# A change to a kernel

A Trainium2 kernel in Tile for eight cores. Each change is traced through the code before it is run; then its result is given, and at the end why.

## The inputs

From the reference program:

~~~python
kernel_name = 'mk_decoder_preln_d1_seqx_r4_b06325'
~~~

The reference program's inputs, by name, type and shape, before any split over the cores:

~~~text
x: bfloat16 [2, 512, 1024]
ctx_4096: bfloat16 [2, 1024, 1024]
L0_attn_Wq: bfloat16 [1024, 1024]
L0_attn_Wk: bfloat16 [1024, 1024]
L0_attn_Wv: bfloat16 [1024, 1024]
L0_attn_Wo: bfloat16 [1024, 1024]
L0_xattn_x1_scale: bfloat16 [1]
L0_xattn_x1_zp: bfloat16 [1]
L0_xattn_x2_scale: bfloat16 [1]
L0_xattn_x2_zp: bfloat16 [1]
L0_ffn_gate_w: bfloat16 [2752, 1024]
L0_ffn_up_w: bfloat16 [2752, 1024]
L0_ffn_down_w: bfloat16 [1024, 2752]
L0_ffn_gate_a: bfloat16 [16, 1024]
L0_ffn_gate_b: bfloat16 [2752, 16]
L0_ffn_up_a: bfloat16 [16, 1024]
L0_ffn_up_b: bfloat16 [2752, 16]
L0_ffn_down_a: bfloat16 [16, 2752]
L0_ffn_down_b: bfloat16 [1024, 16]
~~~

## The kernel

This version passes the check below.

~~~python
import math
import numpy as np
import concourse.bass as bass
import concourse.tile as tile
from concourse import mybir
F32 = mybir.dt.float32
BF = mybir.dt.bfloat16
U8 = mybir.dt.uint8
ALU = mybir.AluOpType
ACTF = mybir.ActivationFunctionType
AX = mybir.AxisListType
GROUPS = [list(range(8))]
EPS = 1e-5
SCALE = 1.0 / math.sqrt(32.0)
HT = [(128 * t, 128) for t in range(9)] + [(1152, 96), (1248, 128)]
def input_shard_spec():
    hg = ("core_b", "hbm")
    return {
        "x": ("core_a", None, None),
        "ctx_4096": ("core_a", None, None),
        "L0_attn_Wq": (hg, None),
        "L0_attn_Wk": (hg, None),
        "L0_attn_Wv": (hg, None),
        "L0_ffn_gate_w": ("hbm", None),
        "L0_ffn_up_w": ("hbm", None),
        "L0_ffn_down_w": (None, "hbm"),
        "L0_ffn_gate_b": ("hbm", None),
        "L0_ffn_up_b": ("hbm", None),
        "L0_ffn_down_a": (None, "hbm"),
    }
def _tables():
    inv = 1.0 / 10000.0 ** (np.arange(0, 32, 2, dtype=np.float64) / 32)
    fr = np.arange(512, dtype=np.float64)[:, None] * inv[None, :]
    emb = np.concatenate([fr, fr], axis=-1)
    cos = np.tile(np.cos(emb).T, (4, 1)).astype(np.float32)
    sin = np.tile(np.sin(emb).T, (4, 1)).astype(np.float32)
    rotT = np.zeros((128, 128), np.float32)
    for h in range(4):
        for j in range(16):
            rotT[32 * h + 16 + j, 32 * h + j] = -1.0
            rotT[32 * h + j, 32 * h + 16 + j] = 1.0
    return (
        np.concatenate([cos, sin], axis=1),
        np.concatenate([rotT, np.eye(128, dtype=np.float32)], axis=1).astype(mybir.dt.np(BF)),
    )
def kernel(tc, ins, outs):
    nc = tc.nc
    out = outs[0]
    x, ctx = ins["x"], ins["ctx_4096"]
    cs_np, ri_np = _tables()
    cs_tab = nc.inline_tensor(cs_np, name="cs_tab")
    ri_tab = nc.inline_tensor(ri_np, name="ri_tab")
    pid_sp = nc.sync.partition_id()
    pid_v = nc.vector.partition_id()
    with (
        tc.sbuf_pool(name="keep", bufs=1) as keep,
        tc.sbuf_pool(name="small", bufs=1) as small,
    ):
        woT = keep.tile([128, 8, 1024], BF, name="woT")
        cq = keep.tile([128, 8, 1024], BF, name="cq")
        gT = keep.tile([128, 8, 1376], BF, name="gT")
        uT = keep.tile([128, 8, 1376], BF, name="uT")
        dT = keep.tile([128, 11, 1024], BF, name="dT")
        aT = keep.tile([128, 8, 128], BF, name="aT")
        daT = keep.tile([128, 11, 128], BF, name="daT")
        bT = keep.tile([128, 1376], BF, name="bT")
        dbT = keep.tile([128, 1024], BF, name="dbT")
        tabs = keep.tile([128, 1024], F32, name="tabs")
        ri = keep.tile([128, 256], BF, name="ri")
        rotT, ident = ri[:, 0:128], ri[:, 128:256]
        ones = keep.tile([128, 32], BF, name="ones")
        epst = keep.tile([128, 1], F32, name="epst")
        xown = keep.tile([128, 1024], BF, name="xown")
        qsc = keep.tile([128, 4], F32, name="qsc")
        qscb = keep.tile([128, 4], BF, name="qscb")
        att = tc.sbuf_pool(name="att", bufs=1)
        with (
            att as ap,
            tc.psum_pool(name="ps1", bufs=2) as ps,
            tc.psum_pool(name="psacc", bufs=1) as psacc,
        ):
            xr = ap.tile([128, 4, 1024], BF, name="xr")
            xnT = ap.tile([128, 8, 512], BF, name="xnT")
            wT = {n: ap.tile([128, 8, 256], BF, name="w" + n) for n in "qkv"}
            nc.scalar.preload_act_table_set("natural_log_exp_and_others")
            for t in range(4):
                nc.sync.dma_start(out=xr[:, t, :], in_=x[0, 128 * t : 128 * t + 128, :])
            nc.gpsimd.dma_start(out=ri[:], in_=ri_tab[:, :])
            nc.gpsimd.dma_start(out=tabs[:], in_=cs_tab[:, :])
            for n, lo in (("q", 0), ("k", 0), ("v", None), ("q", 128), ("k", 128)):
                w = ins["L0_attn_W" + n]
                if lo is None:
                    nc.sync.dma_start_transpose(out=wT[n][:], in_=w[:, :])
                else:
                    nc.sync.dma_start_transpose(
                        out=wT[n][:, :, lo : lo + 128], in_=w[lo : lo + 128, :]
                    )
            nc.vector.memset(ones[:], 1.0)
            nc.vector.memset(epst[:], EPS)
            gbn = ap.tile([128, 11, 128], BF, name="gbn")
            dbn = ap.tile([128, 8, 128], BF, name="dbn")
            nc.gpsimd.memset(gbn[:].bitcast(F32), 0.0)
            nc.gpsimd.memset(dbn[:].bitcast(F32), 0.0)
            nc.gpsimd.memset(aT[:].bitcast(F32), 0.0)
            nc.gpsimd.memset(daT[:].bitcast(F32), 0.0)
            for i, n in enumerate(("x1_scale", "x1_zp", "x2_scale", "x2_zp")):
                nc.gpsimd.dma_start(
                    out=qscb[:, i : i + 1],
                    in_=ins["L0_xattn_" + n][None, :].broadcast_to([128, 1]),
                )
            cr = ap.tile([128, 8, 1024], BF, name="cr")
            for t in range(4):
                nc.sync.dma_start(
                    out=cr[:, 2 * t : 2 * t + 2, :],
                    in_=ctx[0, 256 * t : 256 * t + 256, :].rearrange("(c p) f -> p c f", p=128),
                )
            nc.sync.dma_start(out=xown[:], in_=x[0, bass.ds((pid_sp % 4) * 128, 128), :])
            nc.sync.dma_start_transpose(out=woT[:], in_=ins["L0_attn_Wo"][:, :])
            gw, uw, dw = (ins[f"L0_ffn_{n}_w"] for n in ("gate", "up", "down"))
            WCH = ((0, 384), (384, 768), (768, 1152), (1152, 1376))
            def load_gu(lo, hi):
                nc.sync.dma_start_transpose(out=gT[:, :, lo:hi], in_=gw[lo:hi, :])
                nc.sync.dma_start_transpose(out=uT[:, :, lo:hi], in_=uw[lo:hi, :])
            load_gu(*WCH[0])
            for off, n in ((0, "gate"), (32, "up")):
                b = ins[f"L0_ffn_{n}_b"]
                nc.gpsimd.dma_start(
                    out=gbn[:, 0:9, off : off + 16],
                    in_=b[0:1152, :].rearrange("(t p) r -> p t r", p=128),
                )
                nc.gpsimd.dma_start(out=gbn[0:96, 9, off : off + 16], in_=b[1152:1248, :])
                nc.gpsimd.dma_start(out=gbn[:, 10, off : off + 16], in_=b[1248:1376, :])
            nc.gpsimd.dma_start(
                out=dbn[:, :, 0:16], in_=ins["L0_ffn_down_b"].rearrange("(t p) r -> p t r", p=128)
            )
            cos, sin = tabs[:, 0:512], tabs[:, 512:1024]
            st = ap.tile([128, 4, 2, 6], F32, name="st")
            mv = ap.tile([128, 4, 2], F32, name="mv")
            rs = ap.tile([128, 4], F32, name="rs")
            nm = ap.tile([128, 4], F32, name="nm")
            for t in range(4):
                for c in range(2):
                    nc.vector.bn_stats(st[:, t, c, :], xr[:, t, 512 * c : 512 * c + 512])
                nc.vector.bn_aggr(mv[:, t, :], st[:, t, :, :])
                nc.scalar.activation(rs[:, t : t + 1], mv[:, t, 1:2], ACTF.Ln, bias=epst[:])
                nc.scalar.activation(rs[:, t : t + 1], rs[:, t : t + 1], ACTF.Exp, scale=-0.5)
                nc.vector.scalar_tensor_tensor(
                    nm[:, t : t + 1], mv[:, t, 0:1], -1.0, rs[:, t : t + 1], op0=ALU.mult, op1=ALU.mult
                )
                xn = ap.tile([128, 1024], BF, name="xn", bufs=2)
                nc.scalar.activation(
                    xn[:], xr[:, t, :], ACTF.Identity, bias=nm[:, t : t + 1], scale=rs[:, t : t + 1]
                )
                tp = ps.tile([128, 8, 128], BF, name="tp", tag="a")
                for k in range(8):
                    nc.tensor.transpose(tp[:, k, :], xn[:, 128 * k : 128 * k + 128], ident)
                nc.vector.tensor_copy(xnT[:, :, 128 * t : 128 * t + 128], tp[:])
            qk = {}
            v = ap.tile([128, 4, 256], BF, name="v")
            def proj(n, g):
                p = ps.tile([128, 512], F32, name="pqk", tag="a")
                def mm(k0, k1):
                    for k in range(k0, k1):
                        nc.tensor.matmul(
                            p[:], lhsT=wT[n][:, k, 128 * g : 128 * g + 128], rhs=xnT[:, k, :],
                            start=(k == 0), stop=(k == 7),
                        )
                def fin():
                    raw = ap.tile([128, 512], BF, name="raw", bufs=2)
                    nc.scalar.copy(raw[:], p[:])
                    r = ps.tile([128, 512], F32, name="prot", tag="a")
                    nc.tensor.matmul(r[:], lhsT=rotT, rhs=raw[:], start=True, stop=True)
                    t1 = ap.tile([128, 512], BF, name="t1", bufs=2)
                    t2 = ap.tile([128, 512], BF, name="t2", bufs=2)
                    nc.vector.tensor_tensor(t1[:], p[:], cos, op=ALU.mult)
                    nc.vector.tensor_tensor(t2[:], r[:], sin, op=ALU.mult)
                    o = ap.tile([128, 512], BF, name=f"o{n}{g}")
                    nc.vector.tensor_tensor(o[:], t1[:], t2[:], op=ALU.add)
                    qk[n, g] = o
                return [lambda: mm(0, 4), lambda: (mm(4, 8), fin())]
            def vproj(t):
                p = ps.tile([128, 256], F32, name="pv", tag="a")
                for k in range(8):
                    nc.tensor.matmul(
                        p[:], lhsT=xnT[:, k, 128 * t : 128 * t + 128], rhs=wT["v"][:, k, :],
                        start=(k == 0), stop=(k == 7),
                    )
                nc.vector.tensor_copy(v[:, t, :], p[:])
            send = keep.tile([128, 8, 2, 128], BF, name="send")
            es, acc = {}, {}
            def score(g, kc, half):
                if half == 0:
                    es[g, kc] = ap.tile([128, 4, 512], BF, name="es", bufs=3)
                s = ps.tile([128, 2, 512], F32, name="s", tag="s")
                for j in range(2):
                    h = 2 * half + j
                    nc.tensor.matmul(
                        s[:, j, :],
                        lhsT=qk["k", g][32 * h : 32 * h + 32, 128 * kc : 128 * kc + 128],
                        rhs=qk["q", g][32 * h : 32 * h + 32, :],
                        start=True, stop=True,
                    )
                nc.scalar.activation(
                    es[g, kc][:, 2 * half : 2 * half + 2, :], s[:], ACTF.Exp, scale=SCALE
                )
            def weigh(g, kc):
                if kc == 0:
                    acc[g] = (
                        psacc.tile([128, 512], F32, name="av"),
                        psacc.tile([128, 512], F32, name="den"),
                    )
                av, den = acc[g]
                for h in range(4):
                    nc.tensor.matmul(
                        av[32 * h : 32 * h + 32, :],
                        lhsT=v[:, kc, 128 * g + 32 * h : 128 * g + 32 * h + 32],
                        rhs=es[g, kc][:, h, :], start=(kc == 0), stop=(kc == 3),
                    )
                for h in range(4):
                    nc.tensor.matmul(
                        den[32 * h : 32 * h + 32, :], lhsT=ones[:, 0:32],
                        rhs=es[g, kc][:, h, :], start=(kc == 0), stop=(kc == 3),
                    )
                if kc == 3:
                    rden = ap.tile([128, 512], F32, name="rden", bufs=2)
                    nc.scalar.activation(rden[:], den[:], ACTF.Ln)
                    nc.scalar.activation(rden[:], rden[:], ACTF.Exp, scale=-1.0)
                    for b in range(2):
                        nc.vector.tensor_tensor(
                            send[:, 4 * b : 4 * b + 4, g, :],
                            av[:].rearrange("p (s t) -> p s t", s=4),
                            rden[:].rearrange("p (s t) -> p s t", s=4), op=ALU.mult,
                        )
            for f in proj("q", 0) + proj("k", 0):
                f()
            steps = [(g, kc, half) for g in range(2) for kc in range(4) for half in range(2)]
            fill = {1: [lambda t=t: vproj(t) for t in range(4)]}
            pq = {}
            def lazy(n, i):
                if n not in pq:
                    pq[n] = proj(n, 1)
                pq[n][i]()
            fill[3] = [lambda: lazy("q", 0)]
            fill[4] = [lambda: lazy("q", 1)]
            fill[5] = [lambda: lazy("k", 0)]
            fill[6] = [lambda: lazy("k", 1)]
            for i, st_ in enumerate(steps):
                score(*st_)
                for f in fill.get(i, ()):
                    f()
                if i >= 3 and i % 2 == 1:
                    weigh(*steps[i - 2][:2])
            weigh(1, 3)
            for t0 in range(0, 11, 8):
                p = ps.tile([128, 8, 128], BF, name="pb", tag="a")
                for t in range(t0, min(11, t0 + 8)):
                    lo, n = HT[t]
                    nc.tensor.transpose(p[:, t - t0, 0:n], gbn[0:n, t, :], ident[0:n, 0:n])
                if t0 == 0:
                    nc.vector.tensor_copy(bT[:, 0:1024], p[:].rearrange("p t f -> p (t f)"))
                else:
                    nc.vector.tensor_copy(bT[:, 1024:1152], p[:, 0, :])
                    nc.vector.tensor_copy(bT[:, 1152:1248], p[:, 1, 0:96])
                    nc.vector.tensor_copy(bT[:, 1248:1376], p[:, 2, :])
            p = ps.tile([128, 8, 128], BF, name="pdb", tag="a")
            for t in range(8):
                nc.tensor.transpose(p[:, t, :], dbn[:, t, :], ident)
            nc.vector.tensor_copy(dbT[:], p[:].rearrange("p t f -> p (t f)"))
            nc.vector.tensor_copy(qsc[:], qscb[:])
            inv = keep.tile([128, 2], F32, name="inv")
            nc.vector.reciprocal(inv[:, 0:1], qsc[:, 0:1])
            nc.vector.reciprocal(inv[:, 1:2], qsc[:, 2:3])
            nz = keep.tile([128, 2], F32, name="nz")
            nc.vector.tensor_scalar(nz[:, 0:1], qsc[:, 1:2], -1.0, None, op0=ALU.mult)
            nc.vector.tensor_scalar(nz[:, 1:2], qsc[:, 3:4], -1.0, None, op0=ALU.mult)
            ss = keep.tile([128, 1], F32, name="ss")
            nc.vector.tensor_tensor(ss[:], qsc[:, 0:1], qsc[:, 2:3], op=ALU.mult)
            for t in range(8):
                u = ap.tile([128, 1024], U8, name="cu", bufs=2)
                nc.gpsimd.tensor_scalar(u[:], cr[:, t, :], inv[:, 1:2], qsc[:, 3:4], op0=ALU.mult, op1=ALU.add)
                nc.gpsimd.tensor_scalar(cq[:, t, :], u[:], 1.0, nz[:, 1:2], op0=ALU.mult, op1=ALU.add)
        with (
            tc.sbuf_pool(name="mid", bufs=1) as mp,
            tc.psum_pool(name="ps2", bufs=2) as ps,
        ):
            recv = keep.tile([128, 8, 256], BF, name="recv")
            with tc.collective(replica_groups=GROUPS, shared_outs=[recv[:]], sems=1) as cc:
                (sem,) = cc.sems
                n = cc.remote_dma_broadcast_einops(
                    recv[:], send[:].rearrange("p s g t -> p s (g t)"), remote_sem=sem,
                    rearrange="R p S f -> S p R f",
                )
                cc.wait_inc(sem, n, acquire=[recv[:]])
            at = mp.tile([128, 1024], BF, name="at")
            nc.vector.tensor_copy(
                at[:], recv[:].rearrange("p r f -> p (r f)")[:, bass.ds((pid_v // 4) * 1024, 1024)]
            )
            nc.sync.dma_start_transpose(out=aT[:, :, 0:16], in_=ins["L0_ffn_gate_a"][:, :])
            nc.sync.dma_start_transpose(out=aT[:, :, 32:48], in_=ins["L0_ffn_up_a"][:, :])
            for ch in WCH[1:]:
                load_gu(*ch)
            x1 = mp.tile([128, 1024], F32, name="x1")
            x2 = mp.tile([128, 1024], F32, name="x2")
            st2 = mp.tile([128, 2, 2, 6], F32, name="st2")
            mv2 = mp.tile([128, 2, 2], F32, name="mv2")
            rs2 = mp.tile([128, 2], F32, name="rs2")
            def norm(i, src):
                for c in range(2):
                    nc.vector.bn_stats(st2[:, i, c, :], src[:, 512 * c : 512 * c + 512])
                nc.vector.bn_aggr(mv2[:, i, :], st2[:, i, :, :])
                nc.scalar.activation(rs2[:, i : i + 1], mv2[:, i, 1:2], ACTF.Ln, bias=epst[:])
                nc.scalar.activation(rs2[:, i : i + 1], rs2[:, i : i + 1], ACTF.Exp, scale=-0.5)
            for c in range(2):
                p = ps.tile([128, 512], F32, name="pm", tag="a")
                for k in range(8):
                    nc.tensor.matmul(
                        p[:], lhsT=at[:, 128 * k : 128 * k + 128], rhs=woT[:, k, 512 * c : 512 * c + 512],
                        start=(k == 0), stop=(k == 7),
                    )
                nc.vector.tensor_tensor(
                    x1[:, 512 * c : 512 * c + 512], p[:], xown[:, 512 * c : 512 * c + 512], op=ALU.add
                )
            norm(0, x1)
            q1 = mp.tile([128, 1024], BF, name="q1")
            rsi = mp.tile([128, 1], F32, name="rsi")
            nc.vector.tensor_tensor(rsi[:], rs2[:, 0:1], inv[:, 0:1], op=ALU.mult)
            bi = mp.tile([128, 1], F32, name="bi")
            nc.vector.scalar_tensor_tensor(
                bi[:], mv2[:, 0, 0:1], rsi[:], qsc[:, 1:2], op0=ALU.mult, op1=ALU.subtract
            )
            nc.vector.tensor_scalar(bi[:], bi[:], -1.0, None, op0=ALU.mult)
            f = mp.tile([128, 1024], U8, name="f")
            nc.vector.tensor_scalar(f[:], x1[:], rsi[:], bi[:], op0=ALU.mult, op1=ALU.add)
            nc.vector.tensor_scalar(q1[:], f[:], 1.0, nz[:, 0:1], op0=ALU.mult, op1=ALU.add)
            def transposed(src, dst):
                p = ps.tile([128, 8, 128], BF, name="ptr", tag="a")
                for k in range(8):
                    nc.tensor.transpose(p[:, k, :], src[:, 128 * k : 128 * k + 128], ident)
                nc.vector.tensor_copy(dst, p[:])
            q1T = mp.tile([128, 8, 128], BF, name="q1T")
            transposed(q1, q1T[:])
            for c in range(2):
                p = ps.tile([128, 512], F32, name="pm", tag="a")
                for k in range(8):
                    nc.tensor.matmul(
                        p[:], lhsT=q1T[:, k, :], rhs=cq[:, k, 512 * c : 512 * c + 512],
                        start=(k == 0), stop=(k == 7),
                    )
                nc.vector.scalar_tensor_tensor(
                    x2[:, 512 * c : 512 * c + 512], p[:], ss[:], x1[:, 512 * c : 512 * c + 512],
                    op0=ALU.mult, op1=ALU.add,
                )
            norm(1, x2)
            h = mp.tile([128, 1024], BF, name="h")
            nc.vector.tensor_scalar(
                h[:], x2[:], mv2[:, 1, 0:1], rs2[:, 1:2], op0=ALU.subtract, op1=ALU.mult
            )
            hT = mp.tile([128, 8, 128], BF, name="hT")
            nc.scalar.preload_act_table(ACTF.Silu)
            transposed(h, hT[:])
            hall = mp.tile([128, 8, 1024], BF, name="hall")
            with tc.collective(replica_groups=GROUPS, shared_outs=[hall[:]], sems=1) as cc:
                (sem,) = cc.sems
                n = cc.remote_dma_broadcast_einops(
                    hall[:], hT[:].rearrange("p k t -> p (k t)"), remote_sem=sem, repeat="R p f -> S p R f",
                )
                cc.wait_inc(sem, n, acquire=[hall[:]])
            mate = (pid_v // 2) * 2 + (1 - (pid_v % 2))
            hT2 = mp.tile([128, 8, 128], BF, name="hT2")
            nc.vector.tensor_copy(
                hT2[:].rearrange("p k t -> p (k t)"),
                hall[:].rearrange("p r f -> p (r f)")[:, bass.ds(mate * 1024, 1024)],
            )
            nc.sync.dma_start_transpose(out=daT[:, 0:10, 0:16], in_=ins["L0_ffn_down_a"][:, 0:1280])
            nc.sync.dma_start_transpose(out=daT[:, 10:11, 0:16], in_=ins["L0_ffn_down_a"][:, 1248:1376])
            nc.sync.dma_start_transpose(out=dT[:, 0:10, :], in_=dw[:, 0:1280])
            nc.sync.dma_start_transpose(out=dT[:, 10:11, :], in_=dw[:, 1248:1376])
            def gate_up(hx, name):
                hid = mp.tile([128, 11, 128], BF, name="hid" + name)
                tp = ps.tile([128, 128], F32, name="tlp", tag="a")
                for k in range(8):
                    nc.tensor.matmul(tp[:], lhsT=aT[:, k, :], rhs=hx[:, k, :], start=(k == 0), stop=(k == 7))
                tl = mp.tile([128, 2, 128], BF, name="tl" + name)
                nc.vector.memset(tl[:], 0.0)
                nc.vector.tensor_copy(tl[0:16, 0, :], tp[0:16, :])
                nc.vector.tensor_copy(tl[32:48, 1, :], tp[32:48, :])
                for t0 in range(0, 11, 4):
                    tiles = HT[t0 : t0 + 4]
                    gp = ps.tile([128, 4, 128], F32, name="gp", tag="g")
                    up = ps.tile([128, 4, 128], F32, name="up", tag="u")
                    for i, (lo, m) in enumerate(tiles):
                        for w, p, r0 in ((gT, gp, 0), (uT, up, 1)):
                            for k in range(8):
                                nc.tensor.matmul(
                                    p[0:m, i, :], lhsT=w[:, k, lo : lo + m], rhs=hx[:, k, :],
                                    start=(k == 0), stop=False,
                                )
                            nc.tensor.matmul(
                                p[0:m, i, :], lhsT=bT[:, lo : lo + m], rhs=tl[:, r0, :],
                                start=False, stop=True,
                            )
                    sg = mp.tile([128, 4, 128], F32, name="sg", bufs=2)
                    full = [(0, len(tiles), 128)] if t0 < 8 else [(0, 1, 128), (1, 2, 96), (2, 3, 128)]
                    for a, b, m in full:
                        nc.scalar.activation(sg[0:m, a:b, :], gp[0:m, a:b, :], ACTF.Silu)
                        nc.vector.tensor_tensor(
                            hid[0:m, t0 + a : t0 + b, :], up[0:m, a:b, :], sg[0:m, a:b, :], op=ALU.mult
                        )
                return hid
            hid_o = gate_up(hT, "o")
            hid_m = gate_up(hT2, "m")
            def down(hid, name, width, done):
                tp = ps.tile([128, 128], F32, name="dlp", tag="a")
                for t, (lo, m) in enumerate(HT):
                    nc.tensor.matmul(tp[:], lhsT=daT[0:m, t, :], rhs=hid[0:m, t, :], start=(t == 0), stop=(t == 10))
                dl = mp.tile([128, 128], BF, name="dl" + name)
                nc.vector.tensor_copy(dl[:], tp[:])
                for c in range(1024 // width):
                    sl = slice(width * c, width * c + width)
                    p = ps.tile([128, width], F32, name="pd", tag="d")
                    for t, (lo, m) in enumerate(HT):
                        nc.tensor.matmul(
                            p[:], lhsT=hid[0:m, t, :], rhs=dT[0:m, t, sl], start=(t == 0), stop=False,
                        )
                    nc.tensor.matmul(p[:], lhsT=dl[:], rhs=dbT[:, sl], start=False, stop=True)
                    done(c, sl, p)
            pall = [mp.tile([128, 8, 512], BF, name=f"pall{c}") for c in range(2)]
            yall = [mp.tile([128, 8, 256], BF, name=f"yall{c}") for c in range(4)]
            with tc.collective(
                replica_groups=GROUPS, shared_outs=[t[:] for t in pall + yall], sems=6
            ) as cc:
                def mate_done(c, sl, p):
                    part = mp.tile([128, 512], BF, name=f"part{c}")
                    nc.scalar.copy(part[:], p[:])
                    n = cc.remote_dma_broadcast_einops(
                        pall[c][:], part[:], remote_sem=cc.sems[c], repeat="R p f -> S p R f",
                    )
                    cc.wait_inc(cc.sems[c], n, acquire=[pall[c][:]])
                    nc.vector.tensor_tensor(
                        x2[:, sl], x2[:, sl],
                        pall[c][:].rearrange("p r f -> p (r f)")[:, bass.ds(mate * 512, 512)],
                        op=ALU.add,
                    )
                down(hid_m, "m", 512, mate_done)
                def own_done(c, sl, p):
                    y = mp.tile([128, 256], BF, name=f"y{c}")
                    nc.vector.tensor_tensor(y[:], p[:], x2[:, sl], op=ALU.add)
                    n = cc.remote_dma_broadcast_einops(
                        yall[c][:], y[:], remote_sem=cc.sems[2 + c], repeat="R p f -> S p R f",
                    )
                    cc.wait_inc(cc.sems[2 + c], n, acquire=[yall[c][:]])
                    nc.sync.dma_start(
                        out=out.rearrange("b (s p) f -> p (b s) f", p=128)[:, :, sl], in_=yall[c][:]
                    )
                down(hid_o, "o", 256, own_done)
~~~

## The check

Each version is built for the chip and then run in the instruction-level simulator with its race detector on. The run must end, and the outputs must be finite and agree with the reference within bounds. A version can fail by a data race, a semaphore race, a deadlock, NaN or inf, wrong values, a read of memory that it has not written, or a refusal by the build. The simulator fills memory that was never written with NaN and refuses most reads of bytes that still belong to an earlier tile. Tile gives a tile its slot at its first write; tiles of one tag take their slots in the order in which the code first writes them, while other ready work may be reordered; a deadlock over slots is found when the kernel is built.

## Change 1, to the kernel above

~~~diff
--- before.py
+++ after.py
@@ -50,11 +50,11 @@
     cs_np, ri_np = _tables()
     cs_tab = nc.inline_tensor(cs_np, name="cs_tab")
     ri_tab = nc.inline_tensor(ri_np, name="ri_tab")
-    pid_sp = nc.sync.partition_id()
+    ENG = mybir.EngineType
     pid_v = nc.vector.partition_id()
     with (
         tc.sbuf_pool(name="keep", bufs=1) as keep,
-        tc.sbuf_pool(name="small", bufs=1) as small,
+        tc.manual_schedule(engines={ENG.PE, ENG.Activation, ENG.SP}),
     ):
         woT = keep.tile([128, 8, 1024], BF, name="woT")
         cq = keep.tile([128, 8, 1024], BF, name="cq")
@@ -65,7 +65,6 @@
         daT = keep.tile([128, 11, 128], BF, name="daT")
         bT = keep.tile([128, 1376], BF, name="bT")
         dbT = keep.tile([128, 1024], BF, name="dbT")
-        tabs = keep.tile([128, 1024], F32, name="tabs")
         ri = keep.tile([128, 256], BF, name="ri")
         rotT, ident = ri[:, 0:128], ri[:, 128:256]
         ones = keep.tile([128, 32], BF, name="ones")
@@ -79,6 +78,7 @@
             tc.psum_pool(name="ps1", bufs=2) as ps,
             tc.psum_pool(name="psacc", bufs=1) as psacc,
         ):
+            tabs = ap.tile([128, 1024], F32, name="tabs")
             xr = ap.tile([128, 4, 1024], BF, name="xr")
             xnT = ap.tile([128, 8, 512], BF, name="xnT")
             wT = {n: ap.tile([128, 8, 256], BF, name="w" + n) for n in "qkv"}
@@ -86,8 +86,10 @@
             for t in range(4):
                 nc.sync.dma_start(out=xr[:, t, :], in_=x[0, 128 * t : 128 * t + 128, :])
             nc.gpsimd.dma_start(out=ri[:], in_=ri_tab[:, :])
-            nc.gpsimd.dma_start(out=tabs[:], in_=cs_tab[:, :])
-            for n, lo in (("q", 0), ("k", 0), ("v", None), ("q", 128), ("k", 128)):
+            for n, lo in (("q", 0), ("k", 0), ("t", 0), ("v", None), ("q", 128), ("k", 128)):
+                if n == "t":
+                    nc.sync.dma_start(out=tabs[:], in_=cs_tab[:, :])
+                    continue
                 w = ins["L0_attn_W" + n]
                 if lo is None:
                     nc.sync.dma_start_transpose(out=wT[n][:], in_=w[:, :])
@@ -97,8 +99,8 @@
                     )
             nc.vector.memset(ones[:], 1.0)
             nc.vector.memset(epst[:], EPS)
-            gbn = ap.tile([128, 11, 128], BF, name="gbn")
-            dbn = ap.tile([128, 8, 128], BF, name="dbn")
+            gbn = keep.tile([128, 11, 128], BF, name="gbn")
+            dbn = keep.tile([128, 8, 128], BF, name="dbn")
             nc.gpsimd.memset(gbn[:].bitcast(F32), 0.0)
             nc.gpsimd.memset(dbn[:].bitcast(F32), 0.0)
             nc.gpsimd.memset(aT[:].bitcast(F32), 0.0)
@@ -108,12 +110,12 @@
                     out=qscb[:, i : i + 1],
                     in_=ins["L0_xattn_" + n][None, :].broadcast_to([128, 1]),
                 )
-            cr = ap.tile([128, 8, 1024], BF, name="cr")
             for t in range(4):
                 nc.sync.dma_start(
-                    out=cr[:, 2 * t : 2 * t + 2, :],
+                    out=cq[:, 2 * t : 2 * t + 2, :],
                     in_=ctx[0, 256 * t : 256 * t + 256, :].rearrange("(c p) f -> p c f", p=128),
                 )
+            pid_sp = nc.sync.partition_id()
             nc.sync.dma_start(out=xown[:], in_=x[0, bass.ds((pid_sp % 4) * 128, 128), :])
             nc.sync.dma_start_transpose(out=woT[:], in_=ins["L0_attn_Wo"][:, :])
             gw, uw, dw = (ins[f"L0_ffn_{n}_w"] for n in ("gate", "up", "down"))
@@ -137,26 +139,43 @@
             st = ap.tile([128, 4, 2, 6], F32, name="st")
             mv = ap.tile([128, 4, 2], F32, name="mv")
             rs = ap.tile([128, 4], F32, name="rs")
-            nm = ap.tile([128, 4], F32, name="nm")
-            for t in range(4):
+            qk = {}
+            v = ap.tile([128, 4, 256], BF, name="v")
+            def ln1(t):
                 for c in range(2):
                     nc.vector.bn_stats(st[:, t, c, :], xr[:, t, 512 * c : 512 * c + 512])
                 nc.vector.bn_aggr(mv[:, t, :], st[:, t, :, :])
                 nc.scalar.activation(rs[:, t : t + 1], mv[:, t, 1:2], ACTF.Ln, bias=epst[:])
                 nc.scalar.activation(rs[:, t : t + 1], rs[:, t : t + 1], ACTF.Exp, scale=-0.5)
-                nc.vector.scalar_tensor_tensor(
-                    nm[:, t : t + 1], mv[:, t, 0:1], -1.0, rs[:, t : t + 1], op0=ALU.mult, op1=ALU.mult
-                )
                 xn = ap.tile([128, 1024], BF, name="xn", bufs=2)
-                nc.scalar.activation(
-                    xn[:], xr[:, t, :], ACTF.Identity, bias=nm[:, t : t + 1], scale=rs[:, t : t + 1]
-                )
+                nc.vector.tensor_scalar(
+                    xn[:], xr[:, t, :], mv[:, t, 0:1], rs[:, t : t + 1], op0=ALU.subtract, op1=ALU.mult
+                )
+                return xn
+            def flip(t, xn):
                 tp = ps.tile([128, 8, 128], BF, name="tp", tag="a")
                 for k in range(8):
                     nc.tensor.transpose(tp[:, k, :], xn[:, 128 * k : 128 * k + 128], ident)
-                nc.vector.tensor_copy(xnT[:, :, 128 * t : 128 * t + 128], tp[:])
-            qk = {}
-            v = ap.tile([128, 4, 256], BF, name="v")
+                nc.scalar.copy(xnT[:, :, 128 * t : 128 * t + 128], tp[:])
+            qk0 = ps.tile([128, 2, 512], F32, name="qk0", tag="s")
+            def proj0(t):
+                for i, n in enumerate("qk"):
+                    for k in range(8):
+                        nc.tensor.matmul(
+                            qk0[:, i, 128 * t : 128 * t + 128], lhsT=wT[n][:, k, 0:128],
+                            rhs=xnT[:, k, 128 * t : 128 * t + 128], start=(k == 0), stop=(k == 7),
+                        )
+            def fin(n, g, p, r):
+                raw = ap.tile([128, 512], BF, name="raw", bufs=2)
+                nc.scalar.copy(raw[:], p)
+                nc.tensor.matmul(r, lhsT=rotT, rhs=raw[:], start=True, stop=True)
+                t1 = ap.tile([128, 512], BF, name="t1", bufs=2)
+                t2 = ap.tile([128, 512], BF, name="t2", bufs=2)
+                nc.vector.tensor_tensor(t1[:], p, cos, op=ALU.mult)
+                nc.vector.tensor_tensor(t2[:], r, sin, op=ALU.mult)
+                o = ap.tile([128, 512], BF, name=f"o{n}{g}")
+                nc.vector.tensor_tensor(o[:], t1[:], t2[:], op=ALU.add)
+                qk[n, g] = o
             def proj(n, g):
                 p = ps.tile([128, 512], F32, name="pqk", tag="a")
                 def mm(k0, k1):
@@ -165,19 +184,11 @@
                             p[:], lhsT=wT[n][:, k, 128 * g : 128 * g + 128], rhs=xnT[:, k, :],
                             start=(k == 0), stop=(k == 7),
                         )
-                def fin():
-                    raw = ap.tile([128, 512], BF, name="raw", bufs=2)
-                    nc.scalar.copy(raw[:], p[:])
+                def last():
+                    mm(4, 8)
                     r = ps.tile([128, 512], F32, name="prot", tag="a")
-                    nc.tensor.matmul(r[:], lhsT=rotT, rhs=raw[:], start=True, stop=True)
-                    t1 = ap.tile([128, 512], BF, name="t1", bufs=2)
-                    t2 = ap.tile([128, 512], BF, name="t2", bufs=2)
-                    nc.vector.tensor_tensor(t1[:], p[:], cos, op=ALU.mult)
-                    nc.vector.tensor_tensor(t2[:], r[:], sin, op=ALU.mult)
-                    o = ap.tile([128, 512], BF, name=f"o{n}{g}")
-                    nc.vector.tensor_tensor(o[:], t1[:], t2[:], op=ALU.add)
-                    qk[n, g] = o
-                return [lambda: mm(0, 4), lambda: (mm(4, 8), fin())]
+                    fin(n, g, p[:], r[:])
+                return [lambda: mm(0, 4), last]
             def vproj(t):
                 p = ps.tile([128, 256], F32, name="pv", tag="a")
                 for k in range(8):
@@ -186,6 +197,16 @@
                         start=(k == 0), stop=(k == 7),
                     )
                 nc.vector.tensor_copy(v[:, t, :], p[:])
+            flip(0, ln1(0))
+            for t in range(1, 4):
+                flip(t, ln1(t))
+                proj0(t - 1)
+            proj0(3)
+            rot0 = ps.tile([128, 2, 512], F32, name="rot0", tag="s")
+            fin("q", 0, qk0[:, 0, :], rot0[:, 0, :])
+            fin("k", 0, qk0[:, 1, :], rot0[:, 1, :])
+            vproj(0)
+            vproj(1)
             send = keep.tile([128, 8, 2, 128], BF, name="send")
             es, acc = {}, {}
             def score(g, kc, half):
@@ -231,10 +252,8 @@
                             av[:].rearrange("p (s t) -> p s t", s=4),
                             rden[:].rearrange("p (s t) -> p s t", s=4), op=ALU.mult,
                         )
-            for f in proj("q", 0) + proj("k", 0):
-                f()
             steps = [(g, kc, half) for g in range(2) for kc in range(4) for half in range(2)]
-            fill = {1: [lambda t=t: vproj(t) for t in range(4)]}
+            fill = {0: [lambda: vproj(2)], 1: [lambda: vproj(3)]}
             pq = {}
             def lazy(n, i):
                 if n not in pq:
@@ -251,21 +270,6 @@
                 if i >= 3 and i % 2 == 1:
                     weigh(*steps[i - 2][:2])
             weigh(1, 3)
-            for t0 in range(0, 11, 8):
-                p = ps.tile([128, 8, 128], BF, name="pb", tag="a")
-                for t in range(t0, min(11, t0 + 8)):
-                    lo, n = HT[t]
-                    nc.tensor.transpose(p[:, t - t0, 0:n], gbn[0:n, t, :], ident[0:n, 0:n])
-                if t0 == 0:
-                    nc.vector.tensor_copy(bT[:, 0:1024], p[:].rearrange("p t f -> p (t f)"))
-                else:
-                    nc.vector.tensor_copy(bT[:, 1024:1152], p[:, 0, :])
-                    nc.vector.tensor_copy(bT[:, 1152:1248], p[:, 1, 0:96])
-                    nc.vector.tensor_copy(bT[:, 1248:1376], p[:, 2, :])
-            p = ps.tile([128, 8, 128], BF, name="pdb", tag="a")
-            for t in range(8):
-                nc.tensor.transpose(p[:, t, :], dbn[:, t, :], ident)
-            nc.vector.tensor_copy(dbT[:], p[:].rearrange("p t f -> p (t f)"))
             nc.vector.tensor_copy(qsc[:], qscb[:])
             inv = keep.tile([128, 2], F32, name="inv")
             nc.vector.reciprocal(inv[:, 0:1], qsc[:, 0:1])
@@ -277,7 +281,7 @@
             nc.vector.tensor_tensor(ss[:], qsc[:, 0:1], qsc[:, 2:3], op=ALU.mult)
             for t in range(8):
                 u = ap.tile([128, 1024], U8, name="cu", bufs=2)
-                nc.gpsimd.tensor_scalar(u[:], cr[:, t, :], inv[:, 1:2], qsc[:, 3:4], op0=ALU.mult, op1=ALU.add)
+                nc.gpsimd.tensor_scalar(u[:], cq[:, t, :], inv[:, 1:2], qsc[:, 3:4], op0=ALU.mult, op1=ALU.add)
                 nc.gpsimd.tensor_scalar(cq[:, t, :], u[:], 1.0, nz[:, 1:2], op0=ALU.mult, op1=ALU.add)
         with (
             tc.sbuf_pool(name="mid", bufs=1) as mp,
@@ -291,6 +295,24 @@
                     rearrange="R p S f -> S p R f",
                 )
                 cc.wait_inc(sem, n, acquire=[recv[:]])
+            for t0 in range(0, 11, 8):
+                p = ps.tile([128, 8, 128], BF, name="pb", tag="g")
+                for t in range(t0, min(11, t0 + 8)):
+                    lo, n = HT[t]
+                    nc.tensor.transpose(p[:, t - t0, 0:n], gbn[0:n, t, :], ident[0:n, 0:n])
+                if t0 == 0:
+                    nc.vector.tensor_copy(bT[:, 0:1024], p[:].rearrange("p t f -> p (t f)"))
+                else:
+                    nc.vector.tensor_copy(bT[:, 1024:1152], p[:, 0, :])
+                    nc.vector.tensor_copy(bT[:, 1152:1248], p[:, 1, 0:96])
+                    nc.vector.tensor_copy(bT[:, 1248:1376], p[:, 2, :])
+            p = ps.tile([128, 8, 128], BF, name="pdb", tag="g")
+            for t in range(8):
+                nc.tensor.transpose(p[:, t, :], dbn[:, t, :], ident)
+            nc.vector.tensor_copy(dbT[:], p[:].rearrange("p t f -> p (t f)"))
+            warm = ps.tile([128, 512], F32, name="warm", tag="u")
+            for i in range(16):
+                nc.tensor.matmul(warm[:], lhsT=woT[:, 0, 0:128], rhs=woT[:, i % 8, 0:512], start=True, stop=True)
             at = mp.tile([128, 1024], BF, name="at")
             nc.vector.tensor_copy(
                 at[:], recv[:].rearrange("p r f -> p (r f)")[:, bass.ds((pid_v // 4) * 1024, 1024)]
@@ -356,7 +378,7 @@
                 h[:], x2[:], mv2[:, 1, 0:1], rs2[:, 1:2], op0=ALU.subtract, op1=ALU.mult
             )
             hT = mp.tile([128, 8, 128], BF, name="hT")
-            nc.scalar.preload_act_table(ACTF.Silu)
+            tc.keep_in_program_order(nc.scalar.preload_act_table(ACTF.Silu))
             transposed(h, hT[:])
             hall = mp.tile([128, 8, 1024], BF, name="hall")
             with tc.collective(replica_groups=GROUPS, shared_outs=[hall[:]], sems=1) as cc:
@@ -409,12 +431,14 @@
                 return hid
             hid_o = gate_up(hT, "o")
             hid_m = gate_up(hT2, "m")
-            def down(hid, name, width, done):
+            def down_lora(hid, name):
                 tp = ps.tile([128, 128], F32, name="dlp", tag="a")
                 for t, (lo, m) in enumerate(HT):
                     nc.tensor.matmul(tp[:], lhsT=daT[0:m, t, :], rhs=hid[0:m, t, :], start=(t == 0), stop=(t == 10))
                 dl = mp.tile([128, 128], BF, name="dl" + name)
                 nc.vector.tensor_copy(dl[:], tp[:])
+                return dl
+            def down(hid, dl, width, done):
                 for c in range(1024 // width):
                     sl = slice(width * c, width * c + width)
                     p = ps.tile([128, width], F32, name="pd", tag="d")
@@ -424,6 +448,8 @@
                         )
                     nc.tensor.matmul(p[:], lhsT=dl[:], rhs=dbT[:, sl], start=False, stop=True)
                     done(c, sl, p)
+            dl_o = down_lora(hid_o, "o")
+            dl_m = down_lora(hid_m, "m")
             pall = [mp.tile([128, 8, 512], BF, name=f"pall{c}") for c in range(2)]
             yall = [mp.tile([128, 8, 256], BF, name=f"yall{c}") for c in range(4)]
             with tc.collective(
@@ -441,7 +467,7 @@
                         pall[c][:].rearrange("p r f -> p (r f)")[:, bass.ds(mate * 512, 512)],
                         op=ALU.add,
                     )
-                down(hid_m, "m", 512, mate_done)
+                down(hid_m, dl_m, 512, mate_done)
                 def own_done(c, sl, p):
                     y = mp.tile([128, 256], BF, name=f"y{c}")
                     nc.vector.tensor_tensor(y[:], p[:], x2[:, sl], op=ALU.add)
@@ -452,4 +478,4 @@
                     nc.sync.dma_start(
                         out=out.rearrange("b (s p) f -> p (b s) f", p=128)[:, :, sl], in_=yall[c][:]
                     )
-                down(hid_o, "o", 256, own_done)
+                down(hid_o, dl_o, 256, own_done)
~~~

### Trace

1. Hunks in order.
- `pid_sp` read moves down; `ENG` is added; pool `small` gives way to `tc.manual_schedule(engines={ENG.PE, ENG.Activation, ENG.SP})`.
- `tabs` moves from `keep` to `ap`; its DMA moves from gpsimd to sync, after the first two weight transposes.
- `gbn` and `dbn` move to `keep`; `cr` goes, and ctx lands in `cq`.
- LN1 becomes `ln1`/`flip`; xn is made on vector, xnT copied by scalar.
- `qk0` and `rot0` [128,2,512] F32 in tag "s"; `proj0` by token quarter; `fin` is shared.
- `vproj` calls are redistributed; `fill` changes.
- Bias transposes move to ps2 tag "g"; 16 `warm` matmuls in tag "u".
- Gpsimd quantization reads and writes `cq`.
- `keep_in_program_order` wraps the Silu preload.
- `down_lora` is split out of `down`.

2. Does `small` still have users? No printed line allocates from it. `pid_sp` is now assigned on the line before `xown`, its only use, so the name exists in time.

3. Does SBUF still fit? Bytes per partition, small tiles padded to 32.
- Keep: woT and cq 32768, gT and uT 44032, dT 22528, aT 2048, daT 2816, bT 2752, dbT 2048, ri 512, ones 64, xown 2048, send and recv 8192, gbn 2816, dbn 2048, six small tiles 192. Sum 124864.
- Mid: at 2048, x1 and x2 8192, q1 2048, f 1024, q1T, h, hT, hT2 8192, hall 16384, tl 1024, hid 5632, sg 4096, dl 512, pall 16384, yall 16384, part 2048, y 2048, small tiles 224. Sum 86240.
- Total 211104. The Trainium skill gives about 208 KiB usable, which is 212992, so 1888 remain. Growth over the old version is 4864 − 4096 = 768.
- The att phase is smaller: about 67840 plus keep. The space suffices by this sum, though the margin is small.

4. PSUM. ps1: tag "a" 2 × 1 bank, tag "s" 2 × 2 banks, psacc 2, total 8. `qk0` and `rot0` are 4096 bytes, the same as `s`. ps2: a, g, u, d at two banks each, 8. pb and pdb are 8·128·2 = 2048 bytes, and warm is 2048. No tag grows.

5. Does `start=(k == 0)` in `proj0` damage earlier quarters? At t=0, i=0, eight matmuls fill bank 0 columns 0:128 and end; i=1 does so in bank 1. At t=1 the start on bank 0 clears bits over the whole bank, but by the Trainium skill's PSUM page only bits are cleared, not data. Quarter 0 already finished its eight additions, so its sums stay. At t=3 columns 384:512 close. No two groups of a bank are ever open together.

6. LN1 values. `xn = (xr − mean) * rs` with op0 subtract and op1 mult equals the former scale-plus-bias form. Both scalars are [128,1] F32. `flip` copies tp from PSUM to BF SBUF on scalar, which may read PSUM. First trip: ACT runs Ln, Exp, copy of tp0; PE runs transposes 0, transposes 1, proj0(0). `ln1(2)` needs the xn slot of t=0, freed by transposes 0. tp for t=2 needs the slot of tp0, freed by ACT's copy, which stands earlier in ACT's order. Last: proj0(3) reads xnT columns 384:512 after their copy. Each wait points backward.

7. Does fixed PE and ACT order close a cycle over "s"? Tiles in order are qk0, rot0, s(0), s(1). s(0) needs qk0 read: by the raw copies on ACT and by t1 on DVE, both traced before. s(1) needs rot0 read by t2. ACT holds both raw copies before exp of step 0. raw has two slots, for q and k, so the q copy waits on nothing but qk0. Could ACT and DVE read one qk0 bank together, a collision? Tile orders same-bank accesses of two engines inside a tensor.

8. Tag "a" in the middle: vproj(0), (1), (2), (3) each free through a DVE copy. At i=3 `lazy("q",0)` takes a slot; at i=4 `last` takes the second for prot. At i=5 pqk for k needs the q slot, freed by raw copy and t1, which need the four plus four matmuls and `cos`. At i=6 prot for k needs prot q's release by t2. No backward wait on PE.

9. es has three slots. es[0,3] at i=6 needs es[0,0], last read by weigh(0,0) at i=3. es[1,0] at i=8 needs weigh(0,1) at i=5. av for g=1 at i=11 needs the g=0 normalization, whose Ln and Exp were issued on ACT at i=9. v[:,0..3] are written by i=1, before the first weigh at i=3. All closed by earlier lines.

10. In-place `cq`. Trip t: gpsimd reads cq[:,t,:] into u, then writes cq[:,t,:] from u. The write depends on u, hence on the read; the ctx DMA comes before through Tile's dependency. At t=2 u reuses slot 0 after trip 0's second instruction read it. cq is first read as a matmul operand much later. Both operations work on the same partitions, so core ownership holds.

11. Moved bias block. gbn is fully memset, then loaded; being in `keep`, it survives att's closing. The third "g" tile, pdb, waits on the first pb's copy into bT[:,0:1024]. Columns 1024:1152, 1152:1248 and 1248:1376 follow; unwritten columns of p are not read. bT and dbT have readers only in gate_up and down. `warm` reads woT after its transpose, each matmul has start=True, and nothing reads its output.

12. SP order with transposes. Does any SP instruction wait for something after it? aT and daT transposes wait on early gpsimd memsets, and transposes against remote sends run in program direction; the output DMA is last. tabs is loaded on sync before its first reader, t1, in `fin`. Tables: Ln, Exp and copies precede the Silu preload, which now has a fixed place.

13. `down_lora` names: dlo, dlm, passed as `dl_o`, `dl_m`, with matching arity. dlp uses both "a" slots, each freed by DVE. In `down`, own c=0 needs pd of m c=0, released by ACT's part copy; own c=2 needs own c=0's add, which waits on x2 from pall[0]. That send needs mate work on every core and nothing from `down(hid_o, dl_o, 256, own_done)`, so no ring forms.

14. Weighing: the riskiest new access is `proj0` accumulating four groups in one bank, closed by each group ending at k == 7 before the next start. The fixed PE/ACT order is closed in steps 6 to 9. Residual risk lies in the 1888-byte margin and in the internals of `manual_schedule` and `keep_in_program_order`, whose lines are not printed. A pass is the forecast.

Verdict before the run: it passes the check (chance of passing: 82 in 100).

### Result

The version passed the check.

## Why change 1 passed

A near version was refused by the build:

~~~text
ValueError: Not enough space for pool "mid" with 84.21875 kb per partition, max_allocated=0 in MemoryType.SB. There was 81.90625 kb per partition left
Pool allocated at kernel.py:326
~~~

From that version to this one:

~~~diff
--- before.py
+++ after.py
@@ -66,5 +66,4 @@
         bT = keep.tile([128, 1376], BF, name="bT")
         dbT = keep.tile([128, 1024], BF, name="dbT")
-        tabs = keep.tile([128, 1024], F32, name="tabs")
         ri = keep.tile([128, 256], BF, name="ri")
         rotT, ident = ri[:, 0:128], ri[:, 128:256]
@@ -80,4 +79,5 @@
             tc.psum_pool(name="psacc", bufs=1) as psacc,
         ):
+            tabs = ap.tile([128, 1024], F32, name="tabs")
             xr = ap.tile([128, 4, 1024], BF, name="xr")
             xnT = ap.tile([128, 8, 512], BF, name="xnT")
~~~

The tightest place is SBUF while `keep` and `mid` are open together. The change moves `gbn` (2816 bytes per partition) and `dbn` (2048) from `ap` into `keep`, because their transposes now run after `att` has closed. That adds 4864 bytes for the whole kernel. What pays for it is `tabs = ap.tile([128, 1024], F32, name="tabs")`: 4096 bytes leave `keep` and return when `att` closes, so `keep` grows by only 768.

The near version still has `tabs` in `keep`, and its build stops at pool "mid": 84.21875 kb needed (86240 bytes), 81.90625 kb left (83872). It is 2368 bytes short. The two hunks free 4096, so 87968 are left and 1728 remain unused.

The move is safe because `cos` and `sin`, the only views of `tabs`, are read in `fin`, and every `fin` runs inside `att`. SBUF has room for `tabs` at that point: `ap` comes to about 67840 bytes, less than `mid`.

The deciding rule, that open pools must fit together in a partition, is in the message. The Trainium skill gives only about 208 KiB usable. The kernel before the change kept `tabs` in `keep` but had `gbn` and `dbn` in `ap`, and that protected it.

The trace in hindsight. Step 3 decided it: its 86240 bytes for `mid` equal the message's 84.21875 kb exactly, and its net growth of 768 is right. One figure there is false: "so 1888 remain". It took 208 KiB as exact; the message's 81.90625 kb plus the 4096 bytes of `tabs` gives 87968, less 86240, so 1728 remain. The 160 bytes of difference are not explained by printed lines. Step 14 repeats the false margin of 1888.

The result settles the doubt about that margin and, for the build and simulator only, about `manual_schedule` and `keep_in_program_order`. Step 14 left those two on unprinted lines. Step 12 states the order of transposes against remote sends without quoting a line that orders them; on a chip that is not run. Its clause that the copies precede the Silu preload is too wide: `nc.scalar.copy(part[:], p[:])` in `mate_done` comes after it, and the run accepted that.

To carry over. When a change moves tiles from a pool that closes early into one that stays open, add up in bytes the long-lived pool plus the later pool, and check that whatever was moved out in exchange has its last reader before the early pool closes.
